# A change to a kernel

A Trainium2 kernel in raw Bass. Each change is traced through the code before it is run; then its result is given, and at the end why.

## The inputs

From the reference program:

~~~python
kernel_name = 'mk_conv_preact_d1_conv_nhwc512_r2_c3d0ce'
_drawn_inputs = setup_inputs
def setup_inputs(seed: int=0):
    np.random.seed(seed)
    _w = jnp.asarray
    def _rec_inputs():
        import jax
        import jax.numpy as jnp
        _gk = jax.random.key(seed)
        x = -0.0003957 + 1 * jax.random.normal(jax.random.fold_in(_gk, 1), (8, 56, 56, 256), jnp.float32)
        return x
    x = _rec_inputs()
    def _L0_conv_setup():
        import jax, jax.numpy as jnp
        import numpy as np
        DIM = 256
        HEADS = 8
        HEAD_DIM = DIM // HEADS
        N_WIN = 7
        TOPK = 4
        SCALE = DIM ** (-0.5)
        def _grid2seq(t, rs):
            B, C, H, W = t.shape
            rh, rw = (H // rs[0], W // rs[1])
            t = t.reshape(B, HEADS, HEAD_DIM, rh, rs[0], rw, rs[1])
            t = t.transpose(0, 1, 3, 5, 4, 6, 2)
            return (t.reshape(B, HEADS, rh * rw, rs[0] * rs[1], HEAD_DIM), rh, rw)
        def _seq2grid(t, rh, rw, rs):
            B, m, nreg, _, d = t.shape
            t = t.reshape(B, m, rh, rw, rs[0], rs[1], d)
            t = t.transpose(0, 1, 6, 2, 4, 3, 5)
            return t.reshape(B, m * d, rh * rs[0], rw * rs[1])
        key = jax.random.key(seed)
        ks = jax.random.split(key, 7)
        B, H, W = (8, 56, 56)
        x = jax.random.normal(ks[0], (B, H, W, DIM), dtype=jnp.float32)
        qkv_w = jax.random.normal(ks[1], (3 * DIM, DIM), dtype=jnp.float32) * DIM ** (-0.5)
        qkv_b = jnp.zeros((3 * DIM,), dtype=jnp.float32)
        lepe_w = jax.random.normal(ks[2], (DIM, 1, 3, 3), dtype=jnp.float32) * 0.1
        lepe_b = jnp.zeros((DIM,), dtype=jnp.float32)
        out_w = jax.random.normal(ks[3], (DIM, DIM), dtype=jnp.float32) * DIM ** (-0.5)
        out_b = jnp.zeros((DIM,), dtype=jnp.float32)
        return {'x': x, 'qkv_w': qkv_w, 'qkv_b': qkv_b, 'lepe_w': lepe_w, 'lepe_b': lepe_b, 'out_w': out_w, 'out_b': out_b}
    _L0_conv_all = _L0_conv_setup()
    _L0_conv_in = {k: v for k, v in _L0_conv_all.items() if k in ('qkv_w', 'qkv_b', 'lepe_w', 'lepe_b', 'out_w', 'out_b')}
    del _L0_conv_all
    return {'x': x, 'L0_conv_qkv_w': _L0_conv_in['qkv_w'], 'L0_conv_qkv_b': _L0_conv_in['qkv_b'], 'L0_conv_lepe_w': _L0_conv_in['lepe_w'], 'L0_conv_lepe_b': _L0_conv_in['lepe_b'], 'L0_conv_out_w': _L0_conv_in['out_w'], 'L0_conv_out_b': _L0_conv_in['out_b']}
def setup_inputs(seed=0):
    import zlib
    import numpy as np
    out = dict(_drawn_inputs(seed))
    spreads = {'L0_conv_qkv_b': (0.0, 0.1), 'L0_conv_lepe_b': (0.0, 0.1), 'L0_conv_out_b': (0.0, 0.1)}
    factors = {}
    for name, (base, spread) in spreads.items():
        noise = np.random.default_rng([zlib.crc32(name.encode()), seed]).standard_normal(out[name].shape)
        drawn = base * np.exp(spread * noise) if base else spread * noise
        out[name] = jnp.asarray(drawn.astype(out[name].dtype))
    for name, factor in factors.items():
        out[name] = (out[name] * factor).astype(out[name].dtype)
    return out
~~~

## The kernel

This version passes the check below. Parts that the changes do not touch are left out, as marked.

~~~python
from contextlib import ExitStack
import concourse.bass as bass
from concourse import mybir
F32 = mybir.dt.float32
U32 = mybir.dt.uint32
ALU = mybir.AluOpType
ACT = mybir.ActivationFunctionType
AX = mybir.AxisListType
P = 128
NB, H, W, C = 8, 56, 56, 256
HEADS, HD = 8, 32
NWIN, TOPK = 7, 4
RS = H // NWIN
RT = RS * RS
NREG = NWIN * NWIN
ROW = RS * W
TOK = H * W
KC = C // P
HG = P // HD
KEYS = TOPK * RT
CH = KEYS // P
TT = 2 * W
NT = ROW // TT
PADW = W + 2
TWO = PADW + W
GROUP = C // 32
EPS = 1e-5
SCALE = C ** -0.5
TAPS = 9
MID_TAP = 4
OUTER_TAPS = [t for t in range(TAPS) if t != MID_TAP]
LAST = NWIN - 1
LAST_TAP = KC * (TAPS - 1) - KC
V_SLOTS = 3
K_SLOTS = 2
RING = NWIN + 1
LEPE_RING = NWIN + 3
PAIR = 2 * ROW
PAIR_TILES = PAIR // P
EVEN_TILES = ROW // P
X_BUFFERS = NWIN
BANDS = 3
EARLY_BANKS = 6
ALL = NB * NREG
ROWS = NB * NWIN
A_LEAD = NWIN
X_LEAD = 2 * NWIN
def rows_in_order():
    return range(-X_LEAD - 1, ROWS + 2)
def chunk_places():
    places = {}
    used = [0] * EARLY_BANKS
    n = 0
    for s in rows_in_order():
        banks = EARLY_BANKS if s < -1 else 2
        for key in [("x", s + X_LEAD, 0), ("v", s + A_LEAD, 0), ("out", s - 2, 1), ("v", s + A_LEAD, 1),
                    ("k", s + A_LEAD, 1), ("k", s + A_LEAD, 0), ("out", s - 1, 0), ("vt", s + A_LEAD, 1),
                    ("q", s + A_LEAD + 1, 0), ("vt", s + A_LEAD, 0), ("q", s + A_LEAD + 1, 1), ("x", s + X_LEAD + 1, 1)]:
            if 0 <= key[1] < ROWS:
                places[key] = (n % banks, used[n % banks])
                used[n % banks] += 1
                n += 1
    return places, used
def x_buffers():
    used, last, buffers = [0] * X_BUFFERS, [None] * X_BUFFERS, []
    for n in range(ROWS):
        i = n if n < NWIN else 0
        buffers.append((i, used[i], last[i]))
        used[i] += 1
        last[i] = n
    return buffers
def out_tiles(g):
    return range(EVEN_TILES) if g % 2 == 0 else range(EVEN_TILES, PAIR_TILES)
def attention_kernel(nc, x, w_qkv, w_out, b_qkv, b_out, w_tap, b_tap, ident_d, group_d, v_dram, out):
    x_rows = x.rearrange("h (r j p) c -> (h r) p j c", r=2, p=TT)
    resid_pairs = x.rearrange("h (j p) c -> h p j c", p=P)
    out_pairs = out.rearrange("h (j p) c -> h p j c", p=P)
    place, chunks_in = chunk_places()
    x_buffer = x_buffers()
    with ExitStack() as ctx:
        def sb(name, shape, dt=F32):
            return ctx.enter_context(nc.sbuf_tensor(name, shape, dt))
        def sem(name):
            return ctx.enter_context(nc.semaphore(name))
        wqkv = sb("wqkv", [P, KC, 3 * C])
        wout = sb("wout", [P, KC, C])
        bqkv = sb("bqkv", [P, 3 * KC])
        bq_scaled = sb("bq_scaled", [P, KC])
        bout = sb("bout", [P, C])
        taps = sb("taps", [P, KC, TAPS])
        btap = sb("btap", [P, KC])
        mid_bias = sb("mid_bias", [P, KC])
        ident = sb("ident", [P, P])
        group = sb("group", [P, P])
        x_in = sb("x_in", [TT, NT, C])
        xn = sb("xn", [P, KC, RING, ROW])
        k_all = sb("k_all", [P, 2, KC, TOK])
        q_all = sb("q_all", [P, RING, KC, NWIN, RT])
        lepe = sb("lepe", [P, KC, LEPE_RING, ROW])
        v_band = sb("v_band", [P, BANDS, KC, RS + 2, PADW])
        v_stage = sb("v_stage", [TWO, 4, C])
        resid = sb("resid", [P, 2, PAIR_TILES - EVEN_TILES, C])
        probs = sb("probs", [P, HG, KEYS])
        probs_t = sb("probs_t", [P, 2, 2, 2 * CH * P])
        k_sel = sb("k_sel", [P, K_SLOTS, KC, KEYS])
# ... lines 106 to 112 left out
        stats = sb("stats", [P, KC, NWIN, 6])
# ... lines 114 to 128 left out
        s_bank = ctx.enter_context(nc.psum_tensor("s_bank", [P, HG, 512], F32))
        pt_bank = ctx.enter_context(nc.psum_tensor("pt_bank", [P, 512], F32))
        o_bank = ctx.enter_context(nc.psum_tensor("o_bank", [P, 512], F32))
        chunk_bank = [ctx.enter_context(nc.psum_tensor(f"chunk_bank{i}", [P, 512], F32)) for i in range(2)]
        early_bank = [chunk_bank[0][:, :], chunk_bank[1][:, :], s_bank[:, 0, :], s_bank[:, 1, :], s_bank[:, 2, :],
                      pt_bank[:, :]]
        ident_in, weights_in, idx_in = map(sem, ("ident_in", "weights_in", "idx_in"))
        x_loaded = [sem(f"x_loaded{i}") for i in range(X_BUFFERS)]
        v_stored = sem("v_stored")
        v_sel_in = [sem(f"v_sel_in{i}") for i in range(V_SLOTS)]
        resid_in = [sem(f"resid_in{i}") for i in range(2)]
        out_stored = [sem(f"out_stored{i}") for i in range(2)]
        resid_ready = sem("resid_ready")
        chunk_full = [sem(f"chunk_full{i}") for i in range(EARLY_BANKS)]
        chunk_free = [sem(f"chunk_free{i}") for i in range(EARLY_BANKS)]
        dve_self = sem("dve_self")
        setup_done, zeros_done, edges_clear = sem("setup_done"), sem("zeros_done"), sem("edges_clear")
        x_read, row_normed = sem("x_read"), sem("row_normed")
# ... lines 147 to 157 left out
        probs_turned, probs_t_evac, attn_done, o_row_done = map(
            sem, ("probs_turned", "probs_t_evac", "attn_done", "o_row_done"))
        def side(at, n):
            return s_bank[:, HG - 1, KEYS + at:KEYS + at + n]
        def bank_of(kind, n, k):
            return early_bank[place[kind, n, k][0]]
        def wait_bank(eng, kind, n, k):
            i, before = place[kind, n, k]
            if before:
                eng.wait_ge(chunk_free[i], before)
        def wait_full(eng, kind, n, k):
            i, before = place[kind, n, k]
            eng.wait_ge(chunk_full[i], before + 1)
        def wait_taken(eng, kind, n, k):
            i, before = place[kind, n, k]
            eng.wait_ge(chunk_free[i], before + 1)
        def full(kind, n, k):
            return chunk_full[place[kind, n, k][0]]
        def free(kind, n, k):
            return chunk_free[place[kind, n, k][0]]
        def by_region(flat):
            return flat.rearrange("p (g r c) -> p r g c", g=NWIN, r=RS)
        def by_image(flat):
            return flat.rearrange("p (r g c) -> p r g c", r=RS, g=NWIN)
        def in_image(flat):
            return flat.rearrange("p (r c) -> p r c", c=W)
        def x_place(n):
            i = x_buffer[n][0]
            if i == 0:
                return x_in[:, :, :]
            if i <= 2:
                return resid[0:TT, i - 1, :, :]
            if i <= 4:
                return probs_t[0:TT, i - 3, :, :].rearrange("p a (b c) -> p (a b) c", b=2)
            if i == 5:
                return probs[0:TT, :, :]
            return k_sel[0:TT, :, :, :].rearrange("p a b c -> p (a b) c")
        def resid_place(g):
            return resid[:, g % 2, 0:len(out_tiles(g)), :]
        def pair_tiles(pairs, g):
            tiles = out_tiles(g)
            return pairs[g // 2][:, tiles[0]:tiles[-1] + 1, :]
        def is_row(n):
            return 0 <= n < ROWS
        def is_region(r):
            return 0 <= r < ALL
        N_WEIGHTS = 7
        def chosen(engine, r):
            first = TOPK * (r % NREG)
            return nc.values_load_multi_w_load_instructions(
                idx_row[0:1, (r // NREG) % 2, first:first + TOPK], engines=[engine], min_val=0, max_val=NREG - 1,
                skip_runtime_bounds_check_because="max_index gives one of the 49 regions")[1]
        block = ctx.enter_context(nc.Block())
        @block.sync
        def _(sp):
            def store_values(n):
                b, rr = divmod(n, NWIN)
                for m in range(2):
                    wait_taken(sp, "vt", n, m)
                if b >= 2 and rr == 0:
                    sp.wait_ge(attn_done, NREG * (b - 1))
                for h in range(2):
                    sp.dma_start(v_dram[b % 2, h:RS:2, rr * W:(rr + 1) * W, :].rearrange("q t d -> t q d"),
                                 v_stage[PADW * h:PADW * h + W, :, :]).then_inc(v_stored, 16)
            def select_values(r):
                reg = chosen(mybir.EngineType.SP, r)
                if r >= V_SLOTS:
                    sp.wait_ge(attn_done, r - V_SLOTS + 1)
                kept = v_dram[(r // NREG) % 2]
                for j in range(TOPK):
                    half = RT * (j % 2)
                    sp.dma_start(v_sel[half:half + RT, r % V_SLOTS, j // 2, :],
                                 kept[:, bass.ds(reg[j] * RS, RS), :]).then_inc(v_sel_in[r % V_SLOTS], 16)
            def load_index(b):
                sp.wait_ge(top_done, b + 1)
                if b >= 2:
                    sp.wait_ge(k_sel_done, NREG * (b - 1))
                sp.dma_start(idx_row[:, b % 2, :], top_idx[:, 0:TOPK]).then_inc(idx_in, 16)
            sp.dma_start(ident[:], ident_d).then_inc(ident_in, 16)
            sp.dma_start(group[:], group_d).then_inc(weights_in, 16)
            sp.dma_start(bqkv[:], b_qkv).then_inc(weights_in, 16)
            sp.dma_start(taps[:], w_tap).then_inc(weights_in, 16)
            sp.dma_start(btap[:], b_tap).then_inc(weights_in, 16)
            sp.dma_start(wqkv[:], w_qkv.rearrange("(k p) o -> p k o", p=P)).then_inc(weights_in, 16)
            sp.dma_start(wout[:], w_out.rearrange("(k p) o -> p k o", p=P)).then_inc(weights_in, 16)
            sp.dma_start(bout[:], b_out).then_inc(weights_in, 16)
            for s in rows_in_order():
                rr = s % NWIN
                for rc in range(NWIN):
                    r = s * NWIN + rc
                    if rc == 0 and is_row(s + A_LEAD - 1) and rr:
                        store_values(s + A_LEAD - 1)
                    if rc == 4 and rr == 0 and is_row(s + A_LEAD):
                        load_index((s + A_LEAD) // NWIN)
                    if is_region(r + 2) and (r + 2) % NREG >= 2:
                        select_values(r + 2)
                    if rc == 6 and rr == LAST and is_row(s + A_LEAD):
                        n = s + A_LEAD
                        store_values(n)
                        sp.wait_ge(idx_in, 16 * (n // NWIN + 1))
                        sp.wait_ge(v_stored, 32 * (n + 1))
                        select_values(r + 1)
                        select_values(r + 2)
            for i in range(2):
                sp.wait_ge(out_stored[i], 16 * (ROWS // 2))
        @block.gpsimd
        def _(pool):
            def gather_keys(r):
# ... lines 266 to 273 left out
                for j in range(TOPK):
                    last = pool.tensor_copy(k_sel[:, r % K_SLOTS, :, RT * j:RT * (j + 1)],
                                            k_all[:, b % 2, :, bass.ds(reg[j] * RT, RT)])
                last.then_inc(k_sel_done, 1)
            def halo(n):
                rr = n % NWIN
                wait_taken(pool, "v", n, 0)
                wait_taken(pool, "v", n, 1)
                if n >= BANDS - 1:
                    pool.wait_ge(lepe_rows, n - BANDS + 2)
                here, above, below = n % BANDS, (n - 1) % BANDS, (n + 1) % BANDS
                if rr:
                    last = pool.tensor_copy(v_band[:, above, :, RS + 1, 1:1 + W], v_band[:, here, :, 1, 1:1 + W])
                else:
                    last = pool.memset(v_band[:, above, :, RS + 1, 1:1 + W], 0.0)
                if rr < LAST:
                    last = pool.tensor_copy(v_band[:, below, :, 0, 1:1 + W], v_band[:, here, :, RS, 1:1 + W])
                else:
                    last = pool.memset(v_band[:, below, :, 0, 1:1 + W], 0.0)
                    if n == ROWS - 1:
                        last = pool.memset(v_band[:, here, :, RS + 1, 1:1 + W], 0.0)
                last.then_inc(halo_done, 1)
            def add_bias(g, j):
                if j == 0:
                    pool.wait_ge(resid_in[g % 2], 16 * (g // 2 + 1))
                pool.tensor_tensor(resid[:, g % 2, j, :], resid[:, g % 2, j, :], bout[:, :],
                                   ALU.add).then_inc(resid_ready, 1)
            def load_x(n):
                i, _, before = x_buffer[n]
                if before is not None:
                    wait_full(pool, "x", before, 1)
                    wait_full(pool, "x", before, 0)
                pool.dma_start(x_place(n), x_rows[n]).then_inc(x_loaded[i], 16)
            def load_resid(g):
                if g >= 2:
                    pool.wait_ge(out_stored[g % 2], 16 * (g // 2))
                else:
                    wait_full(pool, "x", NWIN - 1, 0)
                pool.dma_start(resid_place(g), pair_tiles(resid_pairs, g)).then_inc(resid_in[g % 2], 16)
            def store_row(g):
                wait_taken(pool, "out", g, 0)
                wait_taken(pool, "out", g, 1)
                pool.dma_start(pair_tiles(out_pairs, g), resid_place(g)).then_inc(out_stored[g % 2], 16)
            for n in range(X_BUFFERS):
                load_x(n)
            pool.memset(neg_half[:], -0.5).then_inc(zeros_done, 1)
            pool.memset(v_band[:, :, :, :, 0:PADW:PADW - 1].rearrange("p b k r c -> p (b k r) c"), 0.0)
# ... lines 321 to 323 left out
            for s in rows_in_order():
                if s == -1:
                    pool.wait_ge(weights_in, 16 * N_WEIGHTS)
                for rc in range(NWIN):
# ... lines 328 to 330 left out
                    if rc == 3 and s % NWIN == LAST and is_row(s + X_LEAD):
                        pool.wait_ge(var_eps, (s + X_LEAD) // NWIN + 1)
                        pool.tensor_tensor(rstd[:], var2[:], neg_half[:], ALU.pow).then_inc(rstd_ready, 1)
                    if is_row(s - 1) and rc < len(out_tiles(s - 1)):
                        add_bias(s - 1, rc)
                    if rc == 2:
                        for n in range(X_BUFFERS, ROWS):
                            if x_buffer[n][2] == s + X_LEAD:
                                load_x(n)
                    if rc == 4 and is_row(s - 2):
                        store_row(s - 2)
                    if rc == 5 and is_row(s):
                        load_resid(s)
                    if rc == 6 and is_row(s + A_LEAD):
                        halo(s + A_LEAD)
        @block.scalar
        def _(act):
            def x_out(n, k):
                if not is_row(n):
                    return
                wait_full(act, "x", n, k)
                act.copy(xn[:, k, n % RING, :], bank_of("x", n, k)[:, 0:ROW]).then_inc(free("x", n, k), 1)
            def k_out(n, k):
                if not is_row(n):
                    return
                b, rr = divmod(n, NWIN)
                if b >= 2 and rr == 0:
                    act.wait_ge(k_sel_done, NREG * (b - 1))
                wait_full(act, "k", n, k)
                act.activation(by_region(k_all[:, b % 2, k, rr * ROW:(rr + 1) * ROW]),
                               by_image(bank_of("k", n, k)[:, 0:ROW]), ACT.Identity,
                               bias=bqkv[:, KC + k:KC + k + 1]).then_inc(free("k", n, k), 1)
            def v_out(n, k):
                if not is_row(n):
# ... lines 365 to 370 left out
            def mid_tap(n, k):
                if not is_row(n):
                    return
                if n >= LEPE_RING and k == 0:
                    before = n - LEPE_RING
                    if before % 2 == 0:
                        wait_full(act, "out", before + 1, 0)
                    else:
                        wait_full(act, "out", before, 1)
                act.activation(lepe[:, k, n % LEPE_RING, :], bank_of("v", n, k)[:, 0:ROW], ACT.Identity,
                               bias=mid_bias[:, k:k + 1],
                               scale=taps[:, k, MID_TAP:MID_TAP + 1]).then_inc(free("v", n, k), 1)
            def vt_out(n, m):
                if not is_row(n):
                    return
                if n:
                    act.wait_ge(v_stored, 32 * n)
                wait_full(act, "vt", n, m)
                bank = bank_of("vt", n, m)
                act.copy(v_stage[:, 2 * m:2 * m + 2, :].rearrange("p q c -> p (q c)"), bank[0:TWO, :]).then_inc(free("vt", n, m), 1)
            def q_out(n, k):
                if not is_row(n):
                    return
                if n >= RING:
                    act.wait_ge(scores_done, NWIN * (n - RING + 1))
                wait_full(act, "q", n, k)
                act.activation(q_all[:, n % RING, k, :, :].rearrange("p g (r c) -> p r g c", r=RS),
                               by_image(bank_of("q", n, k)[:, 0:ROW]), ACT.Identity,
                               bias=bq_scaled[:, k:k + 1], scale=SCALE).then_inc(free("q", n, k), 1)
            def qk_means_out(b):
                act.wait_ge(qk_full, b + 1)
                for m in range(2 * KC):
                    ins = act.activation(qk_mean[:, m, :], side(NREG * m, NREG),
                                         ACT.Identity, bias=bqkv[:, m:m + 1], scale=1.0 / RT)
                ins.then_inc(qk_taken, 1)
            def exp(r, u):
                act.wait_ge(max_done, 2 * r + u // 2 + 1)
# ... lines 408 to 413 left out
            def probs_t_out(r, hf):
                act.wait_ge(probs_turned, 2 * r + hf + 1)
                if r >= 2 and hf == 0:
                    act.wait_ge(attn_done, r - 1)
                act.copy(probs_t[:, r % 2, hf, :], pt_bank[:, :]).then_inc(probs_t_evac, 1)
            def recips_out(r):
                act.wait_ge(recips_turned, r + 1)
                act.copy(recips_t[:], o_bank[:, P:2 * P]).then_inc(recips_evac, 1)
            for s in rows_in_order():
                xr, ar = s + X_LEAD, s + A_LEAD
                if ar == -1:
                    act.wait_ge(weights_in, 16 * N_WEIGHTS)
                    act.wait_ge(setup_done, 1)
                for rc in range(NWIN):
                    r = s * NWIN + rc
                    if rc == 0:
                        x_out(xr, 1)
                    elif rc == 1:
                        x_out(xr, 0)
                    elif rc == 2:
                        mid_tap(ar, 0)
                    elif rc == 4:
                        k_out(ar, 0)
# ... lines 437 to 467 left out
        def _(dve):
            own = [0]
            def settle(ins):
                own[0] += 1
                ins.then_inc(dve_self, 1)
                dve.wait_ge(dve_self, own[0])
            def prepare():
                dve.wait_ge(weights_in, 16 * N_WEIGHTS)
                for k in range(KC):
                    dve.scalar_tensor_tensor(mid_bias[:, k:k + 1], bqkv[:, 2 * KC + k:2 * KC + k + 1],
                                             taps[:, k, MID_TAP:MID_TAP + 1], btap[:, k:k + 1], ALU.mult, ALU.add)
                dve.tensor_scalar(bq_scaled[:], bqkv[:, 0:KC], SCALE, None, ALU.mult).then_inc(setup_done, 1)
            tap_count = [0]
            tap_at = {}
            def outer_tap(n, i):
# ... lines 483 to 485 left out
                if i < KC:
                    dve.wait_ge(halo_done, min(n + 2, ROWS))
                else:
                    dve.wait_ge(lepe_step, tap_at[n, k])
# ... lines 490 to 493 left out
                if i == LAST_TAP:
                    ins.then_inc(lepe_rows, 1)
                else:
                    tap_count[0] += 1
                    tap_at[n, k] = tap_count[0]
                    ins.then_inc(lepe_step, 1)
            def x_moments(n, k):
                if not is_row(n):
                    return
                b, rr = divmod(n, NWIN)
                if b and rr == 0:
                    dve.wait_ge(mean_done, b)
                wait_taken(dve, "x", n, k)
                dve.bn_stats(stats[:, k, rr, :], xn[:, k, n % RING, :]).then_inc(x_read, 1)
            def x_sums(n, k):
                if not is_row(n):
                    return
                b, rr = divmod(n, NWIN)
                if b and rr == 0:
                    dve.wait_ge(sums_ready, b)
                wait_taken(dve, "x", n, k)
                dve.tensor_reduce(x_sum[:, k, rr * NWIN:(rr + 1) * NWIN],
                                  xn[:, k, n % RING, :].rearrange("p (r g c) -> p g r c", r=RS, g=NWIN), AX.XY,
                                  ALU.add).then_inc(x_read, 1)
            def normalize(n, k):
                if not is_row(n):
                    return
                dve.wait_ge(scale_ready, n // NWIN + 1)
                dve.wait_ge(x_read, 2 * KC * (n + 1))
                row = xn[:, k, n % RING, :]
                dve.tensor_scalar(row, row, rstd[:, k:k + 1], shift[:, k:k + 1], ALU.mult, ALU.add
                                  ).then_inc(row_normed, 1)
            def image_stats(b):
                dve.wait_ge(x_read, 2 * KC * NWIN * (b + 1))
                for k in range(KC):
                    last = dve.bn_aggr(mv[:, k, :], stats[:, k, :, :])
                last.then_inc(mean_done, 1)
            def mean_out(b):
                dve.wait_ge(mean_full, b + 1)
                if b:
                    dve.wait_ge(scale_ready, b)
                dve.tensor_copy(mean[:], side(0, KC)).then_inc(mean_taken, 1)
            def image_var(b):
                dve.wait_ge(mean_taken, b + 1)
                settle(dve.tensor_tensor(dev[:], mv[:, :, 0], mean[:], ALU.subtract))
                settle(dve.tensor_tensor(dev[:], dev[:], dev[:], ALU.mult))
                dve.tensor_tensor(var2[:], dev[:], mv[:, :, 1], ALU.add).then_inc(var_done, 1)
            def image_eps(b):
                dve.wait_ge(var_full, b + 1)
                dve.tensor_scalar(var2[:], side(KC, KC), EPS, None, ALU.add).then_inc(var_eps, 1)
            def image_scale(b):
                dve.wait_ge(rstd_ready, b + 1)
                settle(dve.scalar_tensor_tensor(shift[:], mean[:], -1.0, rstd[:], ALU.mult, ALU.mult))
                dve.tensor_scalar(shift_sum[:], shift[:], float(RT), None, ALU.mult).then_inc(scale_ready, 1)
            def image_sums(b):
                dve.wait_ge(scale_ready, b + 1)
                for k in range(KC):
                    ins = dve.tensor_scalar(xn_sum[:, k, :], x_sum[:, k, :], rstd[:, k:k + 1],
                                            shift_sum[:, k:k + 1], ALU.mult, ALU.add)
                ins.then_inc(sums_ready, 1)
            def affinity_out(b):
                dve.wait_ge(aff_full, b + 1)
                dve.tensor_copy(affinity, side(2 * KC * NREG, NREG)[0:NREG, :]).then_inc(aff_taken, 1)
            def choose(b):
                dve.wait_ge(aff_taken, b + 1)
                if b:
                    dve.wait_ge(idx_in, 16 * b)
                settle(dve.max(top[:], affinity))
                dve.max_index(top_idx[:], top[:], affinity).then_inc(top_done, 1)
            def out_half(g, m):
                if not is_row(g):
                    return
                if m == 0:
                    dve.wait_ge(resid_ready, PAIR_TILES * (g // 2) + out_tiles(g)[-1] + 1)
                wait_full(dve, "out", g, m)
                n = min(2, len(out_tiles(g)) - 2 * m)
                res = resid[:, g % 2, 2 * m:2 * m + n, :].rearrange("p j c -> p (j c)")
                dve.tensor_tensor(res, bank_of("out", g, m)[:, 0:C * n], res, ALU.add).then_inc(free("out", g, m), 1)
            def maximum(r, hf):
                dve.wait_ge(scores_done, r + 1)
                dve.tensor_reduce(neg_max[:, r % 2, 2 * hf:2 * hf + 2], s_bank[:, 2 * hf:2 * hf + 2, 0:KEYS],
                                  AX.X, ALU.max, negate=True).then_inc(max_done, 1)
            def invert(r):
                dve.wait_ge(exp_done, HG * (r + 1))
                dve.reciprocal(rdenom[:, r % 2, :], denom[:, r % 2, :]).then_inc(inv_done, 1)
# ... lines 579 to 584 left out
            def normalize_o(r):
                if r:
                    dve.wait_ge(o_row_done, r)
                dve.wait_ge(attn_done, r + 1)
                dve.tensor_tensor(o_norm[:], o_bank[:, 0:P], recips_t[:], ALU.mult).then_inc(o_normed, 1)
# ... lines 590 to 682 left out
        @block.tensor
        def _(pe):
            pe.wait_ge(ident_in, 16)
            def turn_x(n, k):
                if not is_row(n):
                    return
                i, before, _ = x_buffer[n]
                pe.wait_ge(x_loaded[i], 16 * (before + 1))
                wait_bank(pe, "x", n, k)
                for j in range(NT):
                    last = pe.transpose(bank_of("x", n, k)[:, TT * j:TT * (j + 1)],
                                        x_place(n)[:, j, P * k:P * (k + 1)], ident[0:TT, 0:TT])
                last.then_inc(full("x", n, k), 1)
            def project(kind, n, k, part):
                if not is_row(n):
                    return
                col = C * ("q", "k", "v").index(kind) + P * k
                if part == 0:
                    pe.wait_ge(row_normed, KC * (n + 1))
                    wait_bank(pe, kind, n, k)
                ins = pe.matmul(bank_of(kind, n, k)[:, 0:ROW], wqkv[:, part, col:col + P],
                                xn[:, part, n % RING, :], start=(part == 0), stop=(part == KC - 1))
                if part == KC - 1:
                    ins.then_inc(full(kind, n, k), 1)
            def project_out(g, j):
                if not is_row(g):
                    return
                m, tiles = j // 2, out_tiles(g)
                if j == len(tiles):
                    return
                if j % 2 == 0:
                    pe.wait_ge(o_row_done, NWIN * (g + 1))
                    wait_bank(pe, "out", g, m)
                pair = (g - g % 2) % LEPE_RING
                at = P * tiles[j]
                for k in range(KC):
                    rows = lepe[:, k, pair:pair + 2, :].rearrange("p r t -> p (r t)")
                    ins = pe.matmul(bank_of("out", g, m)[:, C * (j % 2):C * (j % 2 + 1)], rows[:, at:at + P],
                                    wout[:, k, :], start=(k == 0), stop=(k == KC - 1))
                if j % 2 or j == len(tiles) - 1:
                    ins.then_inc(full("out", g, m), 1)
            def turn_v(n, m):
                if not is_row(n):
                    return
                wait_taken(pe, "v", n, 0)
                wait_taken(pe, "v", n, 1)
                wait_bank(pe, "vt", n, m)
                for q in range(2):
                    at = (1 + 2 * (2 * m + q)) * PADW + 1
                    for k in range(KC):
                        two_rows = v_band[:, n % BANDS, k, :, :].rearrange("p r c -> p (r c)")[:, at:at + TWO]
                        last = pe.transpose(bank_of("vt", n, m)[0:TWO, C * q + P * k:C * q + P * (k + 1)],
                                            two_rows, ident[:])
                last.then_inc(full("vt", n, m), 1)
            def group_means(b):
                if b == 0:
                    pe.wait_ge(weights_in, 16 * N_WEIGHTS)
                pe.wait_ge(mean_done, b + 1)
                pe.matmul(side(0, KC), group[:], mv[:, :, 0], start=True, stop=True).then_inc(mean_full, 1)
            def group_vars(b):
                pe.wait_ge(var_done, b + 1)
                pe.matmul(side(KC, KC), group[:], var2[:], start=True, stop=True).then_inc(var_full, 1)
# ... lines 745 to 773 left out
            def turn_probs(r, hf):
                if r or hf:
                    pe.wait_ge(probs_t_evac, 2 * r + hf)
                else:
                    pe.wait_ge(chunk_free[5], chunks_in[5])
                pe.wait_ge(exp_done, HG * r + 2 * hf + 2)
                for u in (2 * hf, 2 * hf + 1):
                    for c in range(CH):
                        at = P * (CH * (u % 2) + c)
                        t = pe.transpose(pt_bank[:, at:at + P], probs[:, u, P * c:P * (c + 1)], ident[:])
                t.then_inc(probs_turned, 1)
# ... lines 785 to 806 left out
            for s in rows_in_order():
                xr, ar = s + X_LEAD, s + A_LEAD
                first, last_row = s % NWIN == 0, s % NWIN == LAST
                for rc in range(NWIN):
# ... lines 811 to 830 left out
                    elif rc == 4 and last_row and is_row(xr):
                        pe.wait_ge(var_eps, xr // NWIN + 1)
                    if is_region(r + 1):
                        scores(r + 1)
                    if is_region(r - 1):
                        attend(r - 1)
                    if rc == 2:
                        project("v", ar, 1, 0)
                    elif rc == 4:
                        project_out(s - 1, 0)
                    if is_region(r):
                        turn_probs(r, 1)
                    if rc == 0:
                        turn_x(xr, 0)
                        project("v", ar, 0, 0)
                        project("v", ar, 0, 1)
                    elif rc == 1:
                        project_out(s - 2, 2)
                        project_out(s - 2, 3)
                    elif rc == 2:
                        project("v", ar, 1, 1)
                    elif rc == 3:
                        project("k", ar, 0, 0)
                    elif rc == 4:
                        project_out(s - 1, 1)
                        turn_v(ar, 1)
                    elif rc == 5:
                        project("q", ar + 1, 0, 0)
# ... lines 859 to 864 left out
                        project("k", ar, 1, 1)
                    elif rc == 5:
                        turn_v(ar, 0)
                    elif rc == 6:
                        turn_x(xr + 1, 1)
def kernel(x, L0_conv_qkv_w, L0_conv_qkv_b, L0_conv_lepe_w, L0_conv_lepe_b, L0_conv_out_w, L0_conv_out_b):
    import numpy as np
    import concourse.bacc as bacc
    from concourse.bass_utils import run_bass_kernel_spmd as run
    def chunked(a):
        a = np.asarray(a)
        return np.ascontiguousarray(np.moveaxis(a.reshape(-1, P, *a.shape[1:]), 0, 1))
    arrays = {
        "x": np.ascontiguousarray(np.asarray(x).reshape(NB * NWIN // 2, PAIR, C)),
        "w_qkv": np.ascontiguousarray(np.asarray(L0_conv_qkv_w).T),
        "w_out": np.ascontiguousarray(np.asarray(L0_conv_out_w).T),
        "b_qkv": chunked(L0_conv_qkv_b),
        "b_out": np.ascontiguousarray(np.broadcast_to(np.asarray(L0_conv_out_b), (P, C))),
        "w_tap": chunked(np.asarray(L0_conv_lepe_w).reshape(C, TAPS)),
        "b_tap": chunked(L0_conv_lepe_b),
        "ident": np.eye(P, dtype=np.float32),
        "group": np.kron(np.eye(P // GROUP), np.full((GROUP, GROUP), 1.0 / GROUP)).astype(np.float32),
    }
    nc = bacc.Bacc("TRN2", target_bir_lowering=False, num_devices=1)
    args = [nc.dram_tensor(f"{n}_dram", list(a.shape), F32, kind="ExternalInput").ap() for n, a in arrays.items()]
    v_dram = nc.dram_tensor("v_dram", [2, RS, NREG * RS, C], F32, kind="Internal").ap()
    out = nc.dram_tensor("out_dram", [NB * NWIN // 2, PAIR, C], F32, kind="ExternalOutput").ap()
    attention_kernel(nc, *args, v_dram, out)
    r = run(nc, [{f"{n}_dram": a for n, a in arrays.items()}], core_ids=[0])
    return r.results[0]["out_dram"].reshape(NB, H, W, C)
~~~

## The check

Each version is built for the chip and then run in the instruction-level simulator with its race detector on. The run must end, and the outputs must be finite and agree with the reference within bounds. A version can fail by a data race, a semaphore race, a deadlock, NaN or inf, wrong values, a read of memory that it has not written, or a refusal by the build. The simulator fills memory that was never written with NaN and refuses most reads of bytes that still belong to an earlier tile.

## Change 1, to the kernel above

~~~diff
--- before.py
+++ after.py
@@ -19,8 +19,6 @@
 HG = P // HD
 KEYS = TOPK * RT
 CH = KEYS // P
-TT = 2 * W
-NT = ROW // TT
 PADW = W + 2
 TWO = PADW + W
 GROUP = C // 32
@@ -35,10 +33,6 @@
 K_SLOTS = 2
 RING = NWIN + 1
 LEPE_RING = NWIN + 3
-PAIR = 2 * ROW
-PAIR_TILES = PAIR // P
-EVEN_TILES = ROW // P
-X_BUFFERS = NWIN
 BANDS = 3
 EARLY_BANKS = 6
 ALL = NB * NREG
@@ -53,30 +47,16 @@
     n = 0
     for s in rows_in_order():
         banks = EARLY_BANKS if s < -1 else 2
-        for key in [("x", s + X_LEAD, 0), ("v", s + A_LEAD, 0), ("out", s - 2, 1), ("v", s + A_LEAD, 1),
+        for key in [("v", s + A_LEAD, 0), ("out", s - 2, 1), ("v", s + A_LEAD, 1),
                     ("k", s + A_LEAD, 1), ("k", s + A_LEAD, 0), ("out", s - 1, 0), ("vt", s + A_LEAD, 1),
-                    ("q", s + A_LEAD + 1, 0), ("vt", s + A_LEAD, 0), ("q", s + A_LEAD + 1, 1), ("x", s + X_LEAD + 1, 1)]:
+                    ("q", s + A_LEAD + 1, 0), ("vt", s + A_LEAD, 0), ("q", s + A_LEAD + 1, 1)]:
             if 0 <= key[1] < ROWS:
                 places[key] = (n % banks, used[n % banks])
                 used[n % banks] += 1
                 n += 1
     return places, used
-def x_buffers():
-    used, last, buffers = [0] * X_BUFFERS, [None] * X_BUFFERS, []
-    for n in range(ROWS):
-        i = n if n < NWIN else 0
-        buffers.append((i, used[i], last[i]))
-        used[i] += 1
-        last[i] = n
-    return buffers
-def out_tiles(g):
-    return range(EVEN_TILES) if g % 2 == 0 else range(EVEN_TILES, PAIR_TILES)
 def attention_kernel(nc, x, w_qkv, w_out, b_qkv, b_out, w_tap, b_tap, ident_d, group_d, v_dram, out):
-    x_rows = x.rearrange("h (r j p) c -> (h r) p j c", r=2, p=TT)
-    resid_pairs = x.rearrange("h (j p) c -> h p j c", p=P)
-    out_pairs = out.rearrange("h (j p) c -> h p j c", p=P)
     place, chunks_in = chunk_places()
-    x_buffer = x_buffers()
     with ExitStack() as ctx:
         def sb(name, shape, dt=F32):
             return ctx.enter_context(nc.sbuf_tensor(name, shape, dt))
@@ -86,20 +66,19 @@
         wout = sb("wout", [P, KC, C])
         bqkv = sb("bqkv", [P, 3 * KC])
         bq_scaled = sb("bq_scaled", [P, KC])
-        bout = sb("bout", [P, C])
+        bout = sb("bout", [P, KC])
         taps = sb("taps", [P, KC, TAPS])
         btap = sb("btap", [P, KC])
         mid_bias = sb("mid_bias", [P, KC])
         ident = sb("ident", [P, P])
         group = sb("group", [P, P])
-        x_in = sb("x_in", [TT, NT, C])
         xn = sb("xn", [P, KC, RING, ROW])
         k_all = sb("k_all", [P, 2, KC, TOK])
         q_all = sb("q_all", [P, RING, KC, NWIN, RT])
         lepe = sb("lepe", [P, KC, LEPE_RING, ROW])
         v_band = sb("v_band", [P, BANDS, KC, RS + 2, PADW])
         v_stage = sb("v_stage", [TWO, 4, C])
-        resid = sb("resid", [P, 2, PAIR_TILES - EVEN_TILES, C])
+        resid = sb("resid", [P, 2, KC, ROW])
         probs = sb("probs", [P, HG, KEYS])
         probs_t = sb("probs_t", [P, 2, 2, 2 * CH * P])
         k_sel = sb("k_sel", [P, K_SLOTS, KC, KEYS])
@@ -133,12 +112,11 @@
         early_bank = [chunk_bank[0][:, :], chunk_bank[1][:, :], s_bank[:, 0, :], s_bank[:, 1, :], s_bank[:, 2, :],
                       pt_bank[:, :]]
         ident_in, weights_in, idx_in = map(sem, ("ident_in", "weights_in", "idx_in"))
-        x_loaded = [sem(f"x_loaded{i}") for i in range(X_BUFFERS)]
+        x_loaded = [sem(f"x_loaded{i}") for i in range(RING)]
         v_stored = sem("v_stored")
         v_sel_in = [sem(f"v_sel_in{i}") for i in range(V_SLOTS)]
         resid_in = [sem(f"resid_in{i}") for i in range(2)]
         out_stored = [sem(f"out_stored{i}") for i in range(2)]
-        resid_ready = sem("resid_ready")
         chunk_full = [sem(f"chunk_full{i}") for i in range(EARLY_BANKS)]
         chunk_free = [sem(f"chunk_free{i}") for i in range(EARLY_BANKS)]
         dve_self = sem("dve_self")
@@ -175,28 +153,14 @@
             return chunk_full[place[kind, n, k][0]]
         def free(kind, n, k):
             return chunk_free[place[kind, n, k][0]]
+        def wait_x(eng, n):
+            eng.wait_ge(x_loaded[n % RING], 16 * (n // RING + 1))
         def by_region(flat):
             return flat.rearrange("p (g r c) -> p r g c", g=NWIN, r=RS)
         def by_image(flat):
             return flat.rearrange("p (r g c) -> p r g c", r=RS, g=NWIN)
         def in_image(flat):
             return flat.rearrange("p (r c) -> p r c", c=W)
-        def x_place(n):
-            i = x_buffer[n][0]
-            if i == 0:
-                return x_in[:, :, :]
-            if i <= 2:
-                return resid[0:TT, i - 1, :, :]
-            if i <= 4:
-                return probs_t[0:TT, i - 3, :, :].rearrange("p a (b c) -> p (a b) c", b=2)
-            if i == 5:
-                return probs[0:TT, :, :]
-            return k_sel[0:TT, :, :, :].rearrange("p a b c -> p (a b) c")
-        def resid_place(g):
-            return resid[:, g % 2, 0:len(out_tiles(g)), :]
-        def pair_tiles(pairs, g):
-            tiles = out_tiles(g)
-            return pairs[g // 2][:, tiles[0]:tiles[-1] + 1, :]
         def is_row(n):
             return 0 <= n < ROWS
         def is_region(r):
@@ -293,28 +257,20 @@
                     if n == ROWS - 1:
                         last = pool.memset(v_band[:, here, :, RS + 1, 1:1 + W], 0.0)
                 last.then_inc(halo_done, 1)
-            def add_bias(g, j):
-                if j == 0:
-                    pool.wait_ge(resid_in[g % 2], 16 * (g // 2 + 1))
-                pool.tensor_tensor(resid[:, g % 2, j, :], resid[:, g % 2, j, :], bout[:, :],
-                                   ALU.add).then_inc(resid_ready, 1)
             def load_x(n):
-                i, _, before = x_buffer[n]
-                if before is not None:
-                    wait_full(pool, "x", before, 1)
-                    wait_full(pool, "x", before, 0)
-                pool.dma_start(x_place(n), x_rows[n]).then_inc(x_loaded[i], 16)
+                if n >= RING:
+                    wait_full(pool, "q", n - RING, 0)
+                    wait_full(pool, "q", n - RING, 1)
+                pool.dma_start(xn[:, :, n % RING, :], x[n]).then_inc(x_loaded[n % RING], 16)
             def load_resid(g):
                 if g >= 2:
                     pool.wait_ge(out_stored[g % 2], 16 * (g // 2))
-                else:
-                    wait_full(pool, "x", NWIN - 1, 0)
-                pool.dma_start(resid_place(g), pair_tiles(resid_pairs, g)).then_inc(resid_in[g % 2], 16)
+                pool.dma_start(resid[:, g % 2, :, :], x[g]).then_inc(resid_in[g % 2], 16)
             def store_row(g):
                 wait_taken(pool, "out", g, 0)
                 wait_taken(pool, "out", g, 1)
-                pool.dma_start(pair_tiles(out_pairs, g), resid_place(g)).then_inc(out_stored[g % 2], 16)
-            for n in range(X_BUFFERS):
+                pool.dma_start(out[g], resid[:, g % 2, :, :]).then_inc(out_stored[g % 2], 16)
+            for n in range(RING):
                 load_x(n)
             pool.memset(neg_half[:], -0.5).then_inc(zeros_done, 1)
             pool.memset(v_band[:, :, :, :, 0:PADW:PADW - 1].rearrange("p b k r c -> p (b k r) c"), 0.0)
@@ -331,12 +287,8 @@
                     if rc == 3 and s % NWIN == LAST and is_row(s + X_LEAD):
                         pool.wait_ge(var_eps, (s + X_LEAD) // NWIN + 1)
                         pool.tensor_tensor(rstd[:], var2[:], neg_half[:], ALU.pow).then_inc(rstd_ready, 1)
-                    if is_row(s - 1) and rc < len(out_tiles(s - 1)):
-                        add_bias(s - 1, rc)
-                    if rc == 2:
-                        for n in range(X_BUFFERS, ROWS):
-                            if x_buffer[n][2] == s + X_LEAD:
-                                load_x(n)
+                    if rc == 0 and RING <= s + X_LEAD + 1 < ROWS:
+                        load_x(s + X_LEAD + 1)
                     if rc == 4 and is_row(s - 2):
                         store_row(s - 2)
                     if rc == 5 and is_row(s):
@@ -345,11 +297,6 @@
                         halo(s + A_LEAD)
         @block.scalar
         def _(act):
-            def x_out(n, k):
-                if not is_row(n):
-                    return
-                wait_full(act, "x", n, k)
-                act.copy(xn[:, k, n % RING, :], bank_of("x", n, k)[:, 0:ROW]).then_inc(free("x", n, k), 1)
             def k_out(n, k):
                 if not is_row(n):
                     return
@@ -372,11 +319,7 @@
                 if not is_row(n):
                     return
                 if n >= LEPE_RING and k == 0:
-                    before = n - LEPE_RING
-                    if before % 2 == 0:
-                        wait_full(act, "out", before + 1, 0)
-                    else:
-                        wait_full(act, "out", before, 1)
+                    wait_full(act, "out", n - LEPE_RING, 1)
                 act.activation(lepe[:, k, n % LEPE_RING, :], bank_of("v", n, k)[:, 0:ROW], ACT.Identity,
                                bias=mid_bias[:, k:k + 1],
                                scale=taps[:, k, MID_TAP:MID_TAP + 1]).then_inc(free("v", n, k), 1)
@@ -426,11 +369,7 @@
                     act.wait_ge(setup_done, 1)
                 for rc in range(NWIN):
                     r = s * NWIN + rc
-                    if rc == 0:
-                        x_out(xr, 1)
-                    elif rc == 1:
-                        x_out(xr, 0)
-                    elif rc == 2:
+                    if rc == 2:
                         mid_tap(ar, 0)
                     elif rc == 4:
                         k_out(ar, 0)
@@ -503,7 +442,7 @@
                 b, rr = divmod(n, NWIN)
                 if b and rr == 0:
                     dve.wait_ge(mean_done, b)
-                wait_taken(dve, "x", n, k)
+                wait_x(dve, n)
                 dve.bn_stats(stats[:, k, rr, :], xn[:, k, n % RING, :]).then_inc(x_read, 1)
             def x_sums(n, k):
                 if not is_row(n):
@@ -511,7 +450,7 @@
                 b, rr = divmod(n, NWIN)
                 if b and rr == 0:
                     dve.wait_ge(sums_ready, b)
-                wait_taken(dve, "x", n, k)
+                wait_x(dve, n)
                 dve.tensor_reduce(x_sum[:, k, rr * NWIN:(rr + 1) * NWIN],
                                   xn[:, k, n % RING, :].rearrange("p (r g c) -> p g r c", r=RS, g=NWIN), AX.XY,
                                   ALU.add).then_inc(x_read, 1)
@@ -564,11 +503,11 @@
                 if not is_row(g):
                     return
                 if m == 0:
-                    dve.wait_ge(resid_ready, PAIR_TILES * (g // 2) + out_tiles(g)[-1] + 1)
+                    dve.wait_ge(resid_in[g % 2], 16 * (g // 2 + 1))
                 wait_full(dve, "out", g, m)
-                n = min(2, len(out_tiles(g)) - 2 * m)
-                res = resid[:, g % 2, 2 * m:2 * m + n, :].rearrange("p j c -> p (j c)")
-                dve.tensor_tensor(res, bank_of("out", g, m)[:, 0:C * n], res, ALU.add).then_inc(free("out", g, m), 1)
+                res = resid[:, g % 2, m, :]
+                dve.scalar_tensor_tensor(res, bank_of("out", g, m)[:, 0:ROW], bout[:, m:m + 1], res, ALU.add,
+                                         ALU.add).then_inc(free("out", g, m), 1)
             def maximum(r, hf):
                 dve.wait_ge(scores_done, r + 1)
                 dve.tensor_reduce(neg_max[:, r % 2, 2 * hf:2 * hf + 2], s_bank[:, 2 * hf:2 * hf + 2, 0:KEYS],
@@ -683,16 +622,6 @@
         @block.tensor
         def _(pe):
             pe.wait_ge(ident_in, 16)
-            def turn_x(n, k):
-                if not is_row(n):
-                    return
-                i, before, _ = x_buffer[n]
-                pe.wait_ge(x_loaded[i], 16 * (before + 1))
-                wait_bank(pe, "x", n, k)
-                for j in range(NT):
-                    last = pe.transpose(bank_of("x", n, k)[:, TT * j:TT * (j + 1)],
-                                        x_place(n)[:, j, P * k:P * (k + 1)], ident[0:TT, 0:TT])
-                last.then_inc(full("x", n, k), 1)
             def project(kind, n, k, part):
                 if not is_row(n):
                     return
@@ -704,22 +633,15 @@
                                 xn[:, part, n % RING, :], start=(part == 0), stop=(part == KC - 1))
                 if part == KC - 1:
                     ins.then_inc(full(kind, n, k), 1)
-            def project_out(g, j):
+            def project_out(g, m, part):
                 if not is_row(g):
                     return
-                m, tiles = j // 2, out_tiles(g)
-                if j == len(tiles):
-                    return
-                if j % 2 == 0:
+                if part == 0:
                     pe.wait_ge(o_row_done, NWIN * (g + 1))
                     wait_bank(pe, "out", g, m)
-                pair = (g - g % 2) % LEPE_RING
-                at = P * tiles[j]
-                for k in range(KC):
-                    rows = lepe[:, k, pair:pair + 2, :].rearrange("p r t -> p (r t)")
-                    ins = pe.matmul(bank_of("out", g, m)[:, C * (j % 2):C * (j % 2 + 1)], rows[:, at:at + P],
-                                    wout[:, k, :], start=(k == 0), stop=(k == KC - 1))
-                if j % 2 or j == len(tiles) - 1:
+                ins = pe.matmul(bank_of("out", g, m)[:, 0:ROW], wout[:, part, P * m:P * (m + 1)],
+                                lepe[:, part, g % LEPE_RING, :], start=(part == 0), stop=(part == KC - 1))
+                if part == KC - 1:
                     ins.then_inc(full("out", g, m), 1)
             def turn_v(n, m):
                 if not is_row(n):
@@ -837,22 +759,21 @@
                     if rc == 2:
                         project("v", ar, 1, 0)
                     elif rc == 4:
-                        project_out(s - 1, 0)
+                        project_out(s - 1, 0, 0)
                     if is_region(r):
                         turn_probs(r, 1)
                     if rc == 0:
-                        turn_x(xr, 0)
                         project("v", ar, 0, 0)
                         project("v", ar, 0, 1)
                     elif rc == 1:
-                        project_out(s - 2, 2)
-                        project_out(s - 2, 3)
+                        project_out(s - 2, 1, 0)
+                        project_out(s - 2, 1, 1)
                     elif rc == 2:
                         project("v", ar, 1, 1)
                     elif rc == 3:
                         project("k", ar, 0, 0)
                     elif rc == 4:
-                        project_out(s - 1, 1)
+                        project_out(s - 1, 0, 1)
                         turn_v(ar, 1)
                     elif rc == 5:
                         project("q", ar + 1, 0, 0)
@@ -865,8 +786,6 @@
                         project("k", ar, 1, 1)
                     elif rc == 5:
                         turn_v(ar, 0)
-                    elif rc == 6:
-                        turn_x(xr + 1, 1)
 def kernel(x, L0_conv_qkv_w, L0_conv_qkv_b, L0_conv_lepe_w, L0_conv_lepe_b, L0_conv_out_w, L0_conv_out_b):
     import numpy as np
     import concourse.bacc as bacc
@@ -875,11 +794,11 @@
         a = np.asarray(a)
         return np.ascontiguousarray(np.moveaxis(a.reshape(-1, P, *a.shape[1:]), 0, 1))
     arrays = {
-        "x": np.ascontiguousarray(np.asarray(x).reshape(NB * NWIN // 2, PAIR, C)),
+        "x": np.ascontiguousarray(np.asarray(x).reshape(ROWS, ROW, KC, P).transpose(0, 3, 2, 1)),
         "w_qkv": np.ascontiguousarray(np.asarray(L0_conv_qkv_w).T),
         "w_out": np.ascontiguousarray(np.asarray(L0_conv_out_w).T),
         "b_qkv": chunked(L0_conv_qkv_b),
-        "b_out": np.ascontiguousarray(np.broadcast_to(np.asarray(L0_conv_out_b), (P, C))),
+        "b_out": chunked(L0_conv_out_b),
         "w_tap": chunked(np.asarray(L0_conv_lepe_w).reshape(C, TAPS)),
         "b_tap": chunked(L0_conv_lepe_b),
         "ident": np.eye(P, dtype=np.float32),
@@ -888,7 +807,7 @@
     nc = bacc.Bacc("TRN2", target_bir_lowering=False, num_devices=1)
     args = [nc.dram_tensor(f"{n}_dram", list(a.shape), F32, kind="ExternalInput").ap() for n, a in arrays.items()]
     v_dram = nc.dram_tensor("v_dram", [2, RS, NREG * RS, C], F32, kind="Internal").ap()
-    out = nc.dram_tensor("out_dram", [NB * NWIN // 2, PAIR, C], F32, kind="ExternalOutput").ap()
+    out = nc.dram_tensor("out_dram", [ROWS, P, KC, ROW], F32, kind="ExternalOutput").ap()
     attention_kernel(nc, *args, v_dram, out)
     r = run(nc, [{f"{n}_dram": a for n, a in arrays.items()}], core_ids=[0])
-    return r.results[0]["out_dram"].reshape(NB, H, W, C)
+    return np.ascontiguousarray(r.results[0]["out_dram"].transpose(0, 3, 2, 1)).reshape(NB, H, W, C)
~~~

### Trace

1. The diff in order.
 - Constants: `TT`, `NT`, `PAIR`, `PAIR_TILES`, `EVEN_TILES` and `X_BUFFERS` go.
 - `chunk_places`: both "x" keys go, so every later chunk's count shifts, and in the early steps some banks too.
 - `x_buffers`, `out_tiles` and the rearranged views go.
 - SBUF: `bout` becomes [P, KC], `x_in` goes, `resid` becomes [P, 2, KC, ROW].
 - Semaphores: `x_loaded` has 8 entries instead of 7, and `resid_ready` goes.
 - Helpers: `wait_x` is added; `x_place`, `resid_place` and `pair_tiles` go.
 - Pool: `add_bias` goes; `load_x` moves x straight into `xn`; `load_resid` and `store_row` take whole rows; the `load_x` call moves to rc 0.
 - ScalarE: `x_out` goes; `mid_tap` waits for `out` of row n - 10, half 1.
 - VectorE: `x_moments` and `x_sums` use `wait_x`; `out_half` adds `bout` per partition.
 - TensorE: `turn_x` goes; `project_out` yields channels by tokens.
 - Host: x, b_out and the output are laid out channels first.

2. Sizes. ROW = 8*56 = 448, so one chunk is 448*4 = 1792 bytes, inside a 2048-byte bank. `x_in` releases 4*256*4 = 4096 bytes per partition, `resid` goes from 8192 to 7168 and `bout` from 1024 to 8. Space shrinks. The semaphore count is level: one more `x_loaded`, one fewer `resid_ready`.

3. Chunk table. Without "x", do banks still follow TensorE's issue order? The list for a step reads v0, out1(s-2), v1, k1, k0, out0(s-1), vt1, q0, vt0, q1. Deleting the x entries from both the table and the issue sequence leaves the relative order alone. In the early steps s < -1 six banks rotate, and later two. `chunks_in[5]` is recomputed from the same table, so the wait in `turn_probs` matches it.

4. Layout. The host array is [56, 128, 2, 448], with element (row, p, k, t) equal to channel k*128 + p. `xn[:, :, n % RING, :]` is [128, 2, 448], so the shapes agree. The old path transposed the same channel block onto partitions, so the contents agree. The host undoes the same transposition on the output.

5. `project_out`. `wout[:, part, P*m:P*(m+1)]` is stationary [128, 128], and `lepe[:, part, g % 10, :]` is moving [128, 448]. The result is output channel by token. `start` on part 0 and `stop` on part 1 form one group per bank. In rc 4 part 0 precedes `turn_probs` and part 1 follows; `turn_probs` writes `pt_bank`, while "out" at those steps lies in a chunk bank. The group is not disturbed.

6. `out_half`. `scalar_tensor_tensor(res, bank, bout[:, m:m+1], res, add, add)` has one PSUM tensor, one SBUF tensor and an SBUF [P, 1] scalar. The Trainium skill's PSUM page allows at most one PSUM tensor input on VectorE, so this is legal. `bout` is loaded under `weights_in`, and VectorE's `prepare` waits 16*7. The count of weight DMAs on that semaphore is still group, bqkv, taps, btap, wqkv, wout, bout = 7.

7. `resid`. `load_resid(g)` for g >= 2 waits `out_stored[g % 2]` >= 16*(g//2), meaning the earlier store of that slot landed. `out_half` waits `resid_in[g % 2]` >= 16*(g//2 + 1) at m 0, and `store_row` waits both halves taken. For g = 0, 1, 2 the values are 16, 16, 32. This is ordered.

8. `lepe`. `mid_tap` for n >= 10 waits `out` of n - 10, half 1. Half 1 is computed at step g + 2, after half 0 at g + 1, and both read `lepe` row g. TensorE matmuls complete in program order, so half 1 full implies the earlier reads are finished.

9. x arrival. `load_x(0..7)` go to slots 0..7, each raising its own `x_loaded`. `wait_x(n)` wants 16*(n//8 + 1): 16 for row 0, 32 for row 8, 112 for row 55. Only one DMA per semaphore is outstanding, since the second is issued after q of the first row, which depends on `row_normed` and through it on the first load.

10. Reuse of an `xn` slot: who reads row n last before `load_x(n + 8)`? The wait is `wait_full(pool, "q", n - RING, 0)` and the same with 1. The readers in `project` are q, k and v. The loop calls `project("q", ar + 1, 0, 0)`, with ar = s + 7, so q of row n is computed at s = n - 8. It calls `project("v", ar, 0, 0)`, `project("v", ar, 1, 1)`, `project("k", ar, 0, 0)` and `project("k", ar, 1, 1)`, so v and k of row n are computed at s = n - 7. The q wait therefore covers the first projection of the row and not the last.

11. First trip by hand. Pool's call is `load_x(s + X_LEAD + 1)` at rc 0 when s + 15 >= 8, so the first is s = -7 with n = 8, slot 0. It waits for q(0, 0) and q(0, 1), both issued by TensorE in step -8. Then the DMA writes `xn[:, :, 0, :]`. In step -7 ar = 0, so TensorE reads `xn[:, part, 0, :]` for v(0) at rc 0 and 2, and for k(0) from rc 3 on.

12. Could another wait order these? Pool's printed waits before this point include `halo(s + A_LEAD)` at rc 6, which in step -8 would be row -1 and is skipped; `halo(0)` comes at rc 6 of step -7, after the load. The wait on `var_eps` in step -8 precedes q(0). `gather_keys` is partly left out, but its region index needs s >= -1 or so, so it does not run at step -7. On TensorE, v(0) waits `row_normed` >= 2, not tied to `x_loaded[0]` at 32. No order exists in either direction.

13. A middle trip. At s = 20, `load_x(35)` takes slot 3 and waits q(27), projected in step 19; v(27) and k(27) read slot 3 in step 20. Pool's latest halo was row 26, so v(27) is unwaited. The last trip, s = 40 with n = 55, slot 7, meets v(47) and k(47) alike. In the removed path `x_out(xr, 1)` at step s wrote the slot of row s + 6, whose v and k belong to step s - 1.

14. Could a deadlock come first? q(0) needs the normalisation of image 0, which needs rows 0 to 6, all loaded up front, and Pool's `rstd` at rc 3 of step -8, ahead of the wait at step -7. Pool's wait is satisfiable, so the DMA does get issued.

15. Weighing. The forecast is an unordered DMA write into `xn` slot 0 against TensorE's reads for v(0) and k(0), present at every reload from row 8 on, independent of schedule. Wrong values would follow if the new x landed early, but the race detector should meet the unordered pair first. The other parts of the diff close on their waits.

Verdict before the run: it fails with a data race (chance of passing: 4 in 100).

### Result

The version failed with a data race.

~~~text
RaceCondition: Single-core race (core 0)
WRITE(xn) without proper synchronization with prior op READ(xn) which is PE instruction #8, but this WRITE is only synchronized with PE instructions through #6. The current op is SDMA packets on SWDGE queue 0 (qPoolDynamic) engines 0,1,2,3,4,5,6,7,8,9,10,11,12,13,14,15 (#8 on engine 0).
Prior Instruction I-51100 :  PE Matmult out=[dt.float32@s_bank_set:[[2048, 128], [1, 448]]] in=[dt.float32@xn_set+3584:[[7168, 128], [1, 448]], dt.float32@wqkv_set+1280:[[1536, 128], [1, 128]]] start_tensor_calc=False stop_tensor_calc=True tile_size=(128, 128) tile_position=(0, 0)  update:S[chunk_full2]++1
Current Instruction I-16810 :  PL DMACopy wait:S[chunk_full1]>=1 out=[dt.float32@xn_set:[[7168, 128], [3584, 2], [1, 448]]] in=[dt.float32@x_dram_set+917504:[[448, 256], [1, 1], [1, 448]]] queue=qPoolDynamic mode=Copy oob_is_err=True cce_op=AluOpType.bypass single_packet=False ant_dge_precooked=False  update:S[x_loaded0]+=16
~~~

## Trying a fix

Step 10 found this fault. PE #8, at offset 1280 of `wqkv` and 3584 of `xn`, is `project("v", 0, 0, 1)`, raising `chunk_full2`; the DMA's wait on `chunk_full1` covers PE only through #6. `load_x` must wait for both k chunks, after `halo`, without stalling gathers.

~~~diff
--- before.py
+++ after.py
@@ -260,6 +260,6 @@
             def load_x(n):
                 if n >= RING:
-                    wait_full(pool, "q", n - RING, 0)
-                    wait_full(pool, "q", n - RING, 1)
+                    wait_full(pool, "k", n - RING, 1)
+                    wait_full(pool, "k", n - RING, 0)
                 pool.dma_start(xn[:, :, n % RING, :], x[n]).then_inc(x_loaded[n % RING], 16)
             def load_resid(g):
@@ -288,6 +288,4 @@
                         pool.wait_ge(var_eps, (s + X_LEAD) // NWIN + 1)
                         pool.tensor_tensor(rstd[:], var2[:], neg_half[:], ALU.pow).then_inc(rstd_ready, 1)
-                    if rc == 0 and RING <= s + X_LEAD + 1 < ROWS:
-                        load_x(s + X_LEAD + 1)
                     if rc == 4 and is_row(s - 2):
                         store_row(s - 2)
@@ -296,4 +294,6 @@
                     if rc == 6 and is_row(s + A_LEAD):
                         halo(s + A_LEAD)
+                    if rc == 6 and RING <= s + X_LEAD + 1 < ROWS:
+                        load_x(s + X_LEAD + 1)
         @block.scalar
         def _(act):
~~~

TensorE issues q of a row one step before v and k, and `project("k", ar, 0, 0)` at rc 3 follows the last v part at rc 2. Full k chunks therefore cover every projection read of the slot. The load still precedes step s + 1, where its row becomes `xr`. The new risk is a deadlock, since Pool waits for TensorE at rc 6; the k chunks likely finish by rc 4, on keys Pool has already gathered. Left-out lines keep some doubt. Chance of passing: 86 in 100.

The patched version passed the check.

The run confirms that the k waits order every reload and that waiting at rc 6 does not deadlock; not run on a chip. The patch cures the fault and keeps direct loading. It gives up issuing the load at rc 0. The try's "must wait for both k chunks, after `halo`" asks for more than the ordering needs: a wait that covers TensorE's last read of the slot is enough, and the place after `halo` is the patch's choice. The cause's "without stalling gathers" is unproven: Pool's later gathers queue behind this wait. "likely finish by rc 4" rested partly on left-out lines.

## Why change 1 failed

The rule, from the code and the race report: a write that reuses a slot must be ordered after every read of the old contents. Here those reads complete in order on TensorE, so a wait that covers the last one covers them all. In the original kernel `x_out` waited for `turn_x`, queued behind those projections. A chip would be exposed too (not run): the Trainium skill's overview says engines synchronize only through semaphores, so a projection could read a raw later row.

The trace in hindsight. The forecast was right. Steps 10 and 11 decided it, and the race is the pair they name. Step 12's exclusion of `gather_keys` ("s >= -1 or so") rested on partly left-out lines; the message settles it for the reported pair. Step 14's claim that the DMA does get issued is borne out. The patched version keeps the layout, `project_out`, `out_half` and `lepe` code of the change, so the check accepts those parts together; it says nothing about a chip.

To carry over. When a DMA starts writing a ring slot directly and an intermediate copy with its waits is removed, list every reader of the slot in issue order and check that the new waits cover them all, up to the last one on each engine.
